# A change to a kernel

A Trainium2 kernel in raw Bass. Each change is traced through the code before it is run; then its result is given, and at the end why.

## The kernel

This version passes the check below. Parts that the changes do not touch are left out, as marked.

~~~python
from contextlib import ExitStack
import numpy as np
import concourse.bass as bass
from concourse import mybir
F32 = mybir.dt.float32
F32R = mybir.dt.float32r
I32 = mybir.dt.int32
ALU = mybir.AluOpType
ACT = mybir.ActivationFunctionType
P = 128
B = 8
L = 2048
C = 512
CT = C // P
N = 2 * L
N1 = 64
N2 = 32
T = 16
SLOTS = 64
# ... lines 20 to 22 left out
GB = B + 1
# ... lines 24 to 26 left out
SUB = 4
Q = T // SUB
BR = 32
D = 4
EARLY = 2
def stage_matrices():
    n1 = np.arange(N1)[:, None, None]
    n2 = np.arange(N2)[None, :, None]
    k1 = np.arange(SLOTS)[None, None, :]
    ang = 2 * np.pi * (((n1 * N2 + n2) * k1) % N) / N
    sign = np.where(n1[:, :, 0] % 2 == 0, 1.0, -1.0)
    s1 = np.zeros((N1, N2, SLOTS, 2))
# ... lines 39 to 47 left out
    s4 = np.zeros((SLOTS, 2, N2, N1))
    a4 = ang.transpose(2, 1, 0)
    s4[:, 0] = 2 * np.cos(a4) / N
    s4[:, 1] = -2 * np.sin(a4) / N
    s4[0, 0] = 1.0 / N
    s4[0, 1] = sign.T / N
    m = np.arange(N2)
    a = 2 * np.pi * ((m[:, None] * m[None, :]) % N2) / N2
    c, s = np.cos(a), np.sin(a)
    fwd = np.zeros((2, N2, 2, N2))
    fwd[0, :, 0], fwd[1, :, 0] = c, s
    fwd[0, :, 1], fwd[1, :, 1] = -s, c
    inv = np.zeros((2, N2, 2, N2))
    inv[0, :, 0], inv[1, :, 0] = c, -s
    inv[0, :, 1], inv[1, :, 1] = s, c
    half = N2 // 2
    fsp = np.zeros((2, N2, 2, N2))
    isp = np.zeros((2, N2, 2, N2))
# ... lines 66 to 72 left out
    for k in range(half):
        b = 2 * np.pi * m * (k + 0.5) / N2
# ... lines 75 to 87 left out
    R = 2 * N2
# ... lines 89 to 97 left out
    t_, h_, n_ = np.meshgrid(np.arange(T), np.arange(2), np.arange(N1), indexing="ij")
    ramp = (n_ * N2 + h_ * T + t_ + 1) / BR
    return {
        "pos": np.linspace(0.0, 1.0, L).astype(np.float32).reshape(1, L),
        "ramp": ramp.astype(np.float32).reshape(1, L),
        "s1": s1.reshape(N1, 2, T, ROWS).transpose(1, 0, 2, 3).reshape(P, T, ROWS).astype(np.float32),
        "s1x": s1x.reshape(1, ROWS).astype(np.float32),
        "s4": s4.reshape(ROWS, N2, N1).astype(np.float32),
        "mid": mid.astype(np.float32),
        "ident": np.eye(P, dtype=np.float32),
# ... lines 108 to 110 left out
def pipelined(eng, outer, tiles, stages):
    fill = max(lag for _, lag in stages)
    def step(i, s, last):
        for stage, lag in stages:
            t = s - lag
            if t >= tiles and not last:
                stage(i + 1, t - tiles)
            elif 0 <= t < tiles:
                stage(i, t)
    for s in range(fill):
        step(0, s, False)
    def one_pass(i, last):
        for s in range(fill, tiles + fill):
            step(i, s, last)
    one_pass(0, False)
    with eng.Fori(1, outer - 1) as i:
        one_pass(i, False)
    one_pass(outer - 1, True)
def old(b, t, n):
    return not (isinstance(b, int) and b * T + t < n)
def hyena_adapter_kernel(nc, x, in_w, in_b, short_w, short_b, fw1, fb1, fw2, fb2, fw3, fb3,
                         out_w, out_b, w_ad, b_ad, ids, weights, consts, out):
    ctx = ExitStack()
    spec1 = nc.dram_tensor("spec1", [ROWS * N2, B, C], F32, kind="Internal").ap()
    spec_f = nc.dram_tensor("spec_f", [ROWS * N2, C], F32, kind="Internal").ap()
    spec3 = nc.dram_tensor("spec3", [ROWS * N2, B, C], F32, kind="Internal").ap()
# ... lines 137 to 144 stand in the diff
        pe.matmul(out_ps, w_hi, d_hi, start=first, stop=False)
        pe.matmul(out_ps, w_hi, d_lo, start=False, stop=False)
        return pe.matmul(out_ps, w_lo, d_hi, start=False, stop=last)
    def prep(fc):
        with ExitStack() as st:
            def sb(name, shape, dt=F32):
                return st.enter_context(nc.sbuf_tensor(name, shape, dt))
            def ps(name, shape):
                return st.enter_context(nc.psum_tensor(name, shape, F32))
            LP = L + 2
            TQ = L // C
            HR = 4
# ... lines 157 to 184 left out
            wraw = sb("wraw", [P, 2, 3 * C])
# ... lines 186 to 230 left out
            block = st.enter_context(nc.Block())
# ... lines 232 to 234 left out
            def _(sp):
                sp.dma_start(w1c[:], fw1.rearrange("a (p b) -> p (a b)", b=1)).then_inc(net_in, 16)
                sp.dma_start(b1c[:], fb1.rearrange("(p b) -> p b", b=1)).then_inc(net_in, 16)
                sp.dma_start(pos, consts["pos"].partition_broadcast(64)).then_inc(net_in, 16)
# ... lines 239 to 242 left out
                sp.dma_start(ramp[:], consts["ramp"].partition_broadcast(2 * BR)).then_inc(w3_in, 16)
                sp.dma_start(tapr[:], short_w.rearrange("(o c) a w -> o (c a w)", o=1).partition_broadcast(P)).then_inc(taps_in, 16)
                sp.dma_start(sbr[:], short_b.rearrange("(a c) -> a c", a=1).partition_broadcast(P)).then_inc(taps_in, 16)
                sp.dma_start(s1[:], consts["s1"]).then_inc(mats_in, 16)
                sp.dma_start(s1x[:], consts["s1x"]).then_inc(mats_in, 16)
                sp.dma_start(bv3[:], in_b.rearrange("(a c) -> a c", a=1).partition_broadcast(P)).then_inc(consts_in, 16)
                sp.dma_start(fc["ident"][:], consts["ident"]).then_inc(consts_in, 16)
                for h in range(2):
                    sp.dma_start(fc["xg0"][h * N1:(h + 1) * N1], by_tile(x[0])[h, :, 0:SUB, :]).then_inc(fc["x_in"][0], 16)
                for kt in range(2):
                    sp.dma_start(wraw[:, kt], in_w[kt * P:(kt + 1) * P, :]).then_inc(w_in[kt], 16)
                for t in range(T):
# ... lines 255 to 260 left out
                    if t in (3, 6):
                        kt = 2 + (3, 6).index(t)
                        sp.wait_ge(w_low, 2 * (kt - 1))
                        sp.dma_start(wraw[:, kt % 2], in_w[kt * P:(kt + 1) * P, :]).then_inc(w_in[kt % 2], 16)
# ... lines 265 to 271 left out
                sp.wait_ge(fc["x_in"][0], 32)
            @block.gpsimd
            def _(pool):
# ... lines 275 to 282 left out
                def s1_lows(k):
                    part = slice(k * (T // 4), (k + 1) * (T // 4))
                    pool.wait_ge(s1_high, k + 1)
                    pool.tensor_tensor(fc["s1l"][:, part], s1[:, part], fc["s1h"][:, part].bitcast(F32), ALU.subtract).then_inc(s1_low, 1)
# ... lines 287 to 295 left out
            def _(act):
# ... lines 297 to 313 left out
                for e in range(T + LAG):
# ... lines 315 to 323 left out
                    if e in HIGH_AT:
                        kt = HIGH_AT.index(e)
                        rows = wraw[:, kt % 2].rearrange("p (c w) -> p c w", w=3)
                        act.wait_ge(w_in[kt % 2], 16 * (kt // 2 + 1))
                        act.activation(fc["wvh"][:, kt], rows[:, :, 0], ACT.Copy).then_inc(w_high, 1)
                        act.activation(fc["wgh"][:, kt], rows[:, :, 2], ACT.Copy).then_inc(w_high, 1)
                    if e in S1_AT:
                        k = S1_AT.index(e)
                        part = slice(k * (T // 4), (k + 1) * (T // 4))
                        act.activation(fc["s1h"][:, part], s1[:, part], ACT.Copy).then_inc(s1_high, 1)
            @block.tensor
            def _(pe):
# ... lines 336 to 346 left out
                def filter_rows(e):
# ... lines 348 to 350 left out
                    for h in range(2):
                        cols = h2[:, e + h * T:e + h * T + (N1 - 1) * N2 + 1:N2]
                        pe.matmul(pA[e % 2][h * N1:(h + 1) * N1, :], cols, w3s[:], start=True, stop=False)
                    pe.matmul(pA[e % 2][:], inside_r[:, where], b3hl[:], start=False, stop=True).then_inc(H_ps, 1)
                def sums(t):
                    if t >= 2:
                        pe.wait_ge(e1_done, t - 1)
                    for h in range(2):
                        cols = cum[:, t + h * T:t + h * T + (N1 - 1) * N2 + 1:N2]
                        pe.matmul(pE[t % 2][h * N1:(h + 1) * N1, :], cols, w3s[:], start=True, stop=False)
                    pe.matmul(pE[t % 2][:], ramp_r[:, t * P:(t + 1) * P], b3hl[:], start=False, stop=True).then_inc(c_ps, 1)
                def stage1(t):
# ... lines 363 to 366 left out
                    for h in range(2):
                        half = slice(h * N1, (h + 1) * N1)
# ... lines 369 to 386 left out
            def _(dve):
# ... lines 388 to 392 left out
                low = slice(BR, 2 * BR)
                dve.tensor_tensor(b3hl[low], b3s[low], b3hl[low].bitcast(F32), ALU.subtract).then_inc(bias_low, 1)
# ... lines 395 to 399 left out
                dve.tensor_copy(fc["bvr"][:], bias[:, 0]).then_inc(b_rows, 1)
                dve.tensor_copy(fc["bgr"][:], bias[:, 2]).then_inc(b_rows, 1)
                dve.wait_ge(taps_in, 32)
                tap = tapr[:].rearrange("p (c w) -> p w c", w=3)
                def w_lows(kt):
                    rows = wraw[:, kt % 2].rearrange("p (c w) -> p c w", w=3)
                    dve.wait_ge(w_high, 2 * kt + 2)
                    dve.tensor_tensor(fc["wvl"][:, kt], rows[:, :, 0], fc["wvh"][:, kt].bitcast(F32), ALU.subtract).then_inc(w_low, 1)
                    dve.tensor_tensor(fc["wgl"][:, kt], rows[:, :, 2], fc["wgh"][:, kt].bitcast(F32), ALU.subtract).then_inc(w_low, 1)
                for t in range(T):
# ... lines 410 to 416 left out
                        dve.wait_ge(s1_ps, t - GR + 1)
                    dve.tensor_tensor(g[:, k], H[:, t % HR], tap[:, 0], ALU.mult).then_inc(tap0, 1)
                    if t >= 1:
                        dve.wait_ge(g_done, t)
                    dve.tensor_tensor(gx[:], H[:, (t + 1) % HR], tap[:, 1], ALU.mult).then_inc(tap1, 1)
                    dve.wait_ge(tap0, t + 1)
                    dve.wait_ge(tap1, t + 1)
                    dve.tensor_tensor(gx[:], g[:, k], gx[:], ALU.add).then_inc(tap01, 1)
                    dve.wait_ge(tap01, t + 1)
                    dve.wait_ge(tap2, t + 1)
                    dve.tensor_tensor(g[:, k], gx[:], gy[:, t % 4], ALU.add).then_inc(g_done, 1)
                    if t == 0:
# ... lines 429 to 435 stand in the diff
            def ps(name, shape=(P, C)):
                return st.enter_context(nc.psum_tensor(name, list(shape), F32))
            s1h, s1l, wvh, wvl, wgh, wgl = (fc[k] for k in ("s1h", "s1l", "wvh", "wvl", "wgh", "wgl"))
            ident, bvr, bgr = fc["ident"], fc["bvr"], fc["bgr"]
            gto = sb("gto", [P, 2, SUB, C])
            xg, x_in = (fc["xg0"], sb("xg1", [P, SUB, C])), fc["x_in"]
            xn = sb("xn", [P, 2, C])
            nth = sb("nth", [P, 2, CT, P], F32R)
            ntl = sb("ntl", [P, 2, CT, P], F32R)
            v = sb("v", [P, 2, C])
            vh = sb("vh", [P, 2, C], F32R)
# ... lines 447 to 455 stand in the diff
            mv = sb("fmv", [P, 2, SUB, 2])
            rstd = sb("frstd", [P, 2, SUB])
            shift = sb("fshift", [P, 2, SUB])
            power = sb("fpower", [P, SUB])
            eps = sb("feps", [P, SUB])
            minus = sb("fminus", [P, SUB])
            psT = [ps("psT0"), ps("psT1")]
            psV = ps("psV")
            psG = ps("psG")
            psS = [ps(f"psS{i}", (P, 2, C)) for i in range(2)]
            ids_in = sem("f_ids_in")
# ... lines 467 to 473 stand in the diff
            x_free = sem("f_x_free")
            bn_step = sem("f_bn_step")
            mv_done = sem("f_mv_done")
            pow_step = sem("f_pow_step")
            norm_ready = sem("f_norm_ready")
            xn_done = sem("f_xn_done")
            t_ps = sem("f_t_ps")
            nt_hi = sem("f_nt_hi")
            nt_lo = sem("f_nt_lo")
            v_ps = sem("f_v_ps")
            v_done = sem("f_v_done")
            v0_out = sem("f_v0_out")
# ... lines 486 to 489 left out
            s_stored, g_stored = mc["s_stored"], mc["g_stored"]
            g_ps = sem("f_g_ps")
            g_out = sem("f_g_out")
            block = st.enter_context(nc.Block())
            MIX = CT + 1
            def tile_no(b, t):
                return b * T + t
            def group_no(b, t):
                return b * Q + t // SUB
            @block.sync
            def _(sp):
                sp.dma_start(wgt[:], weights.rearrange("(a n) -> a n", a=1).partition_broadcast(P)).then_inc(ids_in, 16)
                sp.dma_start(idst[:], ids.rearrange("(a n) -> a n", a=1)).then_inc(ids_in, 16)
                def load_adapter(b, t):
                    if t != 1:
                        return
                    if isinstance(b, int) and b == 0:
                        sp.wait_ge(ids_in, 32)
                    which = sp.value_load(idst[0:1, b:b + 1] if isinstance(b, int) else idst[0:1, bass.ds(b, 1)],
                                          min_val=0, max_val=NADAPT - 1)
                    if old(b, t, T):
                        sp.wait_ge(ad_used, MIX * b)
                    sp.dma_start(ad_load[:], w_ad[bass.ds(which, 1)].rearrange("a (t p) d -> (a p) t d", p=P)).then_inc(ad_in, 16)
                    sp.dma_start(adb_load[:], b_ad[bass.ds(which, 1)].partition_broadcast(P)).then_inc(ad_in, 16)
                def load_x(b, t):
                    if t % SUB or (isinstance(b, int) and b == 0 and t == 0):
                        return
                    slot = (t // SUB) % 2
                    sp.wait_ge(x_free, group_no(b, t) + 1)
                    for h in range(2):
                        sp.dma_start(xg[slot][h * N1:(h + 1) * N1], by_tile(x[b])[h, :, t:t + SUB, :]).then_inc(x_in[slot], 16)
                def save_v0(b, t):
# ... lines 522 to 524 left out
                def store(b, t):
                    if t % SUB != SUB - 1:
                        return
                    slot = (t // SUB) % 2
                    sp.wait_ge(s_out, tile_no(b, t) + 1)
                    rows = spec1.rearrange("(r h t) b c -> b h r t c", h=2, t=T)[b]
                    for h in range(2):
                        sp.dma_start(rows[h, :, t - SUB + 1:t + 1, :], s1o[:, slot, h]).then_inc(s_stored[slot], 16)
                def store_gate(b, t):
                    if t % SUB != SUB - 1:
                        return
                    slot = (t // SUB) % 2
                    sp.wait_ge(g_out, tile_no(b, t) + 1)
                    sp.sem_inc(passed_sp, 1)
                    sp.dma_start(gate_d[b, t // SUB], gto[:, slot].rearrange("p t c -> p (t c)")).then_inc(g_stored[slot], 16)
                def load_first_groups(b, t):
                    if not (isinstance(b, int) and b == B - 1 and t in (2, 5)):
                        return
                    g = (2, 5).index(t)
                    if g == 0:
# ... lines 545 to 560 stand in the diff
                def norm(b, t):
                    slot = (t // SUB) % 2
                    act.wait_ge(norm_ready, group_no(b, t) + 1)
                    if old(b, t, 2):
                        act.wait_ge(t_ps, tile_no(b, t) - 1)
                    op = act.activation(xn[:, t % 2], xg[slot][:, t % SUB], ACT.Identity,
                                        bias=shift[:, slot, t % SUB:t % SUB + 1],
                                        scale=rstd[:, slot, t % SUB:t % SUB + 1])
                    op.then_inc(xn_done, 1)
                def nt_high(b, t):
                    act.wait_ge(t_ps, tile_no(b, t) + 1)
                    if old(b, t, 2):
                        act.wait_ge(g_ps, tile_no(b, t) - 1)
                    act.activation(nth[:, t % 2], psT[t % 2][:].rearrange("p (k r) -> p k r", k=CT), ACT.Copy).then_inc(nt_hi, 1)
# ... lines 575 to 579 left out
                def s_copy(b, t):
                    slot = (t // SUB) % 2
                    act.wait_ge(s_ps, tile_no(b, t) + 1)
                    if t % SUB == 0 and old(b, t, 2 * SUB):
                        act.wait_ge(s_stored[slot], 32 * (b * (Q // 2) + t // (2 * SUB)))
                    act.activation(s1o[:, slot, :, t % SUB], psS[t % 2][:], ACT.Copy).then_inc(s_out, 1)
# ... lines 586 to 589 left out
                pipelined(act, B, T, [(s_pair, 5), (nt_high, 3), (v_high, 4), (norm, 1)])
            @block.gpsimd
            def _(pool):
# ... lines 593 to 595 left out
                pool.memset(ad_sum[:], 0.0).then_inc(ad_clear, 1)
                pool.memset(adb_sum[:], 0.0).then_inc(ad_clear, 1)
                pool.wait_ge(power_set, 3)
                def scalars(b, t):
                    if t % SUB:
                        return
                    slot = (t // SUB) % 2
# ... lines 603 to 606 left out
                    pool.tensor_tensor(rstd[:, slot], mv[:, slot, :, 1], eps[:], ALU.add).then_inc(pow_step, 1)
                    pool.tensor_tensor(shift[:, slot], mv[:, slot, :, 0], minus[:], ALU.mult).then_inc(pow_step, 1)
                    pool.wait_ge(pow_step, 3 * n + 2)
                    pool.tensor_tensor(rstd[:, slot], rstd[:, slot], power[:], ALU.pow).then_inc(pow_step, 1)
                    pool.wait_ge(pow_step, 3 * n + 3)
                    pool.tensor_tensor(shift[:, slot], shift[:, slot], rstd[:, slot], ALU.mult).then_inc(norm_ready, 1)
# ... lines 613 to 615 left out
                pipelined(pool, B, T, [(scalars, 0), (v_low, 4)])
            @block.tensor
            def _(pe):
                def turn(b, t):
# ... lines 620 to 622 left out
                    for kt in range(CT):
                        mm = pe.transpose(psT[t % 2][:, kt * P:(kt + 1) * P], xn[:, t % 2, kt * P:(kt + 1) * P], ident[:])
                    mm.then_inc(t_ps, 1)
                def project_v(b, t):
# ... lines 627 to 629 left out
                    for kt in range(CT):
                        mm = mm3(pe, psV[:], nth[:, t % 2, kt], ntl[:, t % 2, kt], wvh[:, kt], wvl[:, kt],
                                 kt == 0, kt == CT - 1)
                    mm.then_inc(v_ps, 1)
                def project_g(b, t):
                    if old(b, t, 1):
                        pe.wait_ge(g_out, tile_no(b, t))
                    for kt in range(CT):
                        mm = mm3(pe, psG[:], nth[:, t % 2, kt], ntl[:, t % 2, kt], wgh[:, kt], wgl[:, kt],
                                 kt == 0, kt == CT - 1)
                    mm.then_inc(g_ps, 1)
                def stage1(b, t):
# ... lines 642 to 644 left out
                    lo, hi = slice(0, N1), slice(N1, P)
# ... lines 646 to 660 left out
                pipelined(pe, B, T, [(stage1_pair, 5), (turn_pair, 2), (project_v, 4), (project_g, 4)])
            @block.vector
            def _(dve):
                dve.sem_inc(x_free, 2)
                def moments(b, t):
                    if t % SUB:
                        return
                    slot = (t // SUB) % 2
                    n = group_no(b, t)
                    dve.wait_ge(x_in[slot], 32 * (b * (Q // 2) + t // (2 * SUB) + 1))
                    for i in range(SUB):
                        dve.bn_stats(stats[:, slot, i], xg[slot][:, i]).then_inc(bn_step, 1)
# ... lines 673 to 676 left out
                    for i in range(SUB):
                        dve.bn_aggr(mv[:, slot, i], stats[:, slot, i]).then_inc(mv_done, 1)
                def nt_low(b, t):
                    dve.wait_ge(nt_hi, tile_no(b, t) + 1)
                    dve.tensor_tensor(ntl[:, t % 2], psT[t % 2][:].rearrange("p (k r) -> p k r", k=CT),
# ... lines 682 to 691 left out
                def g_bias(b, t):
                    slot = (t // SUB) % 2
                    dve.wait_ge(g_ps, tile_no(b, t) + 1)
                    if t % SUB == 0 and old(b, t, 2 * SUB):
                        dve.wait_ge(g_stored[slot], 16 * (b * (Q // 2) + t // (2 * SUB)))
                    dve.tensor_tensor(gto[:, slot, t % SUB], psG[:], bgr[:], ALU.add).then_inc(g_out, 1)
                def mix(b, t):
                    if t >= MIX:
                        return
                    dve.wait_ge(ad_in, 32 * (b + 1))
                    dve.wait_ge(ad_clear, 2)
                    if old(b, t, 1):
                        dve.wait_ge(ad_used, MIX * b + t)
                    if isinstance(b, int) and b == 0:
                        dve.wait_ge(ids_in, 32)
                    w = wgt[:, b:b + 1] if isinstance(b, int) else wgt[:, bass.ds(b, 1)]
                    src, dst = (adb_load[:], adb_sum[:]) if t == CT else (ad_load[:, t], ad_sum[:, t])
                    dve.scalar_tensor_tensor(dst, src, w, dst, ALU.mult, ALU.add).then_inc(ad_used, 1)
                pipelined(dve, B, T, [(nt_low, 3), (v_bias, 4), (moments, 0), (g_bias, 4), (mix, 9)])
    def middle(bc, mc):
        with ExitStack() as st:
            def sb(name, shape, dt=F32):
                return st.enter_context(nc.sbuf_tensor(name, shape, dt))
            def ps(name, shape):
                return st.enter_context(nc.psum_tensor(name, shape, F32))
            RA = 2
            RM = 4
            R2 = 2 * N2
            PAIRS = B // 2
            mats, xin, wo = mc["mats"], mc["xin"], mc["wide"]
            spec = sb("m_spec", [P, 2, 2, KG, C])
# ... lines 723 to 729 stand in the diff
            low = sem("m_low")
            x_in = [sem(f"m_x_in{i}") for i in range(2)]
            last_in = [sem(f"m_last_in{i}") for i in range(2)]
            a_ps = sem("m_a_ps")
            f_ps = sem("m_f_ps")
            f_done = sem("m_f_done")
            m_done = sem("m_m_done")
            w_ps = sem("m_w_ps")
            w_out = sem("m_w_out")
            stored = bc["spec_stored"]
            block = st.enter_context(nc.Block())
            GS = 2 + PAIRS
# ... lines 742 to 749 left out
            def at_first(i, s, groups=1):
                return isinstance(i, int) and i == 0 and s // GS < groups
            def rows_of(spec_dram, g):
                if isinstance(g, int):
# ... lines 754 to 756 left out
            def _(sp):
                for slot in range(2):
                    sp.wait_ge(mc["s_stored"][slot], 32 * B * Q // 2)
                for g in range(2):
                    sp.dma_start(xin[:, g, B - 1], rows_of(spec1, g)[:, B - 1]).then_inc(last_in[g], 16)
                for slot in range(2):
                    sp.wait_ge(mc["g_stored"][slot], 16 * B * Q // 2)
                def load(i, s):
                    if s % GS or at_first(i, s, 2):
                        return
                    par = s // GS
                    sp.wait_ge(a_ps, (group(i, s) - 1) * PAIRS)
                    sp.dma_start(xin[:, par, B], rows_of(spec_f, group(i, s))).then_inc(x_in[par], 16)
                    sp.dma_start(xin[:, par, 0:B], rows_of(spec1, group(i, s))).then_inc(x_in[par], 16)
                def load_w(i, s):
# ... lines 772 to 791 stand in the diff
                    sp.dma_start(bc["fin"][:, t], spec3.rearrange("(r h t) b c -> b t r h c", h=2, t=T)[0, t]).then_inc(bc["f_in"][t], 16)
            @block.gpsimd
            def _(pool):
                pool.wait_ge(high, 1)
                pool.tensor_tensor(bc["wol"][:], wraw[:], bc["woh"][:].bitcast(F32), ALU.subtract).then_inc(low, 1)
            @block.tensor
            def _(pe):
                pe.wait_ge(mc["mats_in"], 16)
                def forward(i, s):
                    par, k = s // GS, s % GS
                    first = at_first(i, s)
                    g = group(i, s)
                    if k == 0:
                        if at_first(i, s, 2):
                            pe.wait_ge(mc["early_in"][par], 32)
# ... lines 807 to 813 left out
                    else:
                        if k == GS - 1 and at_first(i, s, 2):
# ... lines 816 to 823 left out
                    for q in range(2):
                        for slot in range(KG):
                            mm = pe.matmul(psA[k % RA][half[q], slot, :], w[half[slot]],
                                           xin[half[slot], par, B if k < 2 else 2 * (k - 2) + q, :], start=True, stop=True)
                    mm.then_inc(f_ps if k < 2 else a_ps, 1)
                def inverse(i, s):
                    pair = s % GS - 2
                    n = pair_no(i, s)
                    first = at_first(i, s)
                    if not (first and pair < 2):
                        pe.wait_ge(w_out, n - 1)
                    for part in range(2):
# ... lines 836 to 839 left out
                        for slot in range(KG):
                            for q in range(2):
                                mm = pe.matmul(psW[pair % 2][half[slot], q, :], ws[slot][half[q]],
                                               m[half[q], pair % RM, part, slot, :],
# ... lines 844 to 851 left out
                pipelined(pe, GROUPS // 2, S, [(forward, 0), (inverse_early, 2), (inverse_last, 3)])
            @block.scalar
            def _(act):
                def spectrum(i, s):
# ... lines 856 to 859 left out
                    if not at_first(i, s, 2):
                        act.wait_ge(m_done, 2 * (group(i, s) - 1) * PAIRS)
                    act.activation(spec[:, s // GS, k], psA[k][:], ACT.Copy).then_inc(f_done, 1)
                def out_copy(i, s):
# ... lines 864 to 866 left out
                    if pair == 0 and at_first(i, s, 2):
                        act.wait_ge(mc["s_stored"][par], 32 * B * Q // 2)
                    if pair % 2 == 0 and not at_first(i, s, 2):
# ... lines 870 to 878 left out
                def out_last(i, s):
                    if s % GS == GS - 1:
                        out_copy(i, s)
                def w_high(i, s):
                    if isinstance(i, int) and i > 0 and s == GS:
                        act.wait_ge(w_in, 16)
                        act.activation(bc["woh"][:], wraw[:], ACT.Copy).then_inc(high, 1)
                pipelined(act, GROUPS // 2, S, [(spectrum, 0), (out_early, 2), (out_last, 3), (w_high, 3)])
            @block.vector
            def _(dve):
                def product(i, s):
                    par, k = s // GS, s % GS
                    if k < 2:
                        return
                    n = pair_no(i, s)
                    dve.wait_ge(a_ps, n + 1)
                    for part in range(2):
                        if k == 2:
                            dve.wait_ge(f_done, 2 * group(i, s) + part + 1)
                        if part == 0 and not at_first(i, s):
# ... lines 899 to 913 stand in the diff
            ol = sb("b_ol", [P, 2, C], F32R)
            y = sb("b_y", [P, 2, C])
            z = sb("b_z", [P, 2, C])
            yb = sb("b_yb", [P, D, C])
            zh = sb("b_zh", [P, 2, C], F32R)
            zl = sb("b_zl", [P, 2, C], F32R)
            v0 = sb("b_v0", [P, B, C])
            edge_b = sb("b_edge_b", [P, T - EARLY, 2, C])
            stats = sb("b_stats", [P, 6])
            mv = sb("b_mv", [P, 2])
            rstd = sb("b_rstd", [P, 2])
            shift = sb("b_shift", [P, 2])
# ... lines 926 to 933 left out
            edge_in, v0_in, f_in, g_in, x_in = (bc[k] for k in ("edge_in", "v0_in", "f_in", "g_in", "x_in"))
# ... lines 935 to 962 left out
            out_stored = [sem(f"b_out_stored{i}") for i in range(D)]
            block = st.enter_context(nc.Block())
            def no(b, t):
                return b * T + t
            def early(b, t):
                return isinstance(b, int) and b == 0 and t < EARLY
            def edge(q, t):
                return edge_a[:, t, q] if t < EARLY else edge_b[:, t - EARLY, q]
            TURN_AT = (1, 3)
            def turned_at(b, t):
                if isinstance(b, int) and b == 0 and t in TURN_AT:
# ... lines 974 to 976 left out
            def _(sp):
                def load_edges(b, t):
                    if not (isinstance(b, int) and b == 0) or t < EARLY:
                        return
                    if t == EARLY:
                        for par in range(2):
                            sp.wait_ge(bc["spec_stored"][1][par], 16 * GROUPS // 2)
                    for q in range(2):
                        sp.dma_start(edge(q, t), edge_f[q][:, t * C:(t + 1) * C]).then_inc(edge_in[t], 16)
                def load_v0(b, t):
                    if isinstance(b, int) and b == 0 and t >= T - B + 1:
                        k = t - (T - B)
                        sp.dma_start(v0[:, k], first_v[k].rearrange("(a c) -> a c", a=1).partition_broadcast(P)).then_inc(v0_in, 16)
                def load_conv(b, t):
# ... lines 991 to 994 left out
                    sp.dma_start(fin[:, t % 2], spec3.rearrange("(r h t) b c -> b t r h c", h=2, t=T)[b, t]).then_inc(f_in[t % 2], 16)
                def load_gate(b, t):
# ... lines 997 to 1000 left out
                    sp.dma_start(gin[:, t % 2], gate_d[b, t // SUB].rearrange("p (s c) -> s p c", s=SUB)[t % SUB]).then_inc(g_in[t % 2], 16)
                def load_x(b, t):
                    if early(b, t):
                        return
                    if old(b, t, D):
                        sp.wait_ge(y_done, no(b, t) - D + 1)
                    for h in range(2):
                        sp.dma_start(xin[h * N1:(h + 1) * N1, t % D], by_tile(x[b])[h, :, t]).then_inc(x_in[t % D], 16)
                pipelined(sp, B, T, [(load_conv, 0), (load_edges, 0), (load_gate, 0), (load_x, 0), (load_v0, 0)])
            @block.gpsimd
            def _(pool):
                pool.memset(power[:], -0.5).then_inc(power_set, 1)
# ... lines 1013 to 1019 stand in the diff
                        pool.wait_ge(z_done, no(b, t) - 1)
                    r, m = rstd[:, t % 2:t % 2 + 1], shift[:, t % 2:t % 2 + 1]
                    pool.tensor_tensor(r, mv[:, 1:2], eps[:], ALU.add).then_inc(pow_step, 1)
                    pool.tensor_tensor(m, mv[:, 0:1], minus[:], ALU.mult).then_inc(pow_step, 1)
                    pool.wait_ge(pow_step, 3 * no(b, t) + 2)
                    pool.tensor_tensor(r, r, power[:], ALU.pow).then_inc(pow_step, 1)
                    pool.wait_ge(pow_step, 3 * no(b, t) + 3)
                    pool.tensor_tensor(m, m, r, ALU.mult).then_inc(norm_ready, 1)
                def correct(b, t):
                    if old(b, t, 2):
                        pool.wait_ge(o_done, no(b, t) - 1)
                    pool.sem_inc(passed_pool, 1)
                    pool.wait_ge(edge_in[t], 32)
                    at_start = isinstance(b, int) and b == 0
                    if t == 0:
                        pool.wait_ge(v0_in, 16 if at_start else 16 * B)
                    v0b = v0_first[:] if at_start else v0[:, b] if isinstance(b, int) else v0[:, bass.ds(b, 1)].rearrange("p a c -> p (a c)")
# ... lines 1037 to 1039 left out
                def bias_y(b, t):
                    pool.wait_ge(y_done, no(b, t) + 1)
                    if old(b, t, D):
                        pool.wait_ge(res_done, no(b, t) - D + 1)
                    pool.tensor_tensor(yb[:, t % D], y[:, t % 2], bfr[:], ALU.add).then_inc(yb_done, 1)
                pipelined(pool, B, T, [(correct, 0), (scalars, 3), (bias_y, 3)])
            @block.scalar
            def _(act):
# ... lines 1048 to 1061 left out
                        act.wait_ge(ff_ps, no(b, t) - 1)
                    act.activation(zh[:, t % 2], psT[:], ACT.Copy).then_inc(z_hi, 1)
                def store(b, t):
                    act.wait_ge(res_done, no(b, t) + 1)
                    for h in range(2):
                        act.dma_start(by_tile(out[b])[h, :, t], res[h * N1:(h + 1) * N1, t % D]).then_inc(out_stored[t % D], 16)
                def w_high(b, t):
                    for d in turned_at(b, t):
                        act.wait_ge(wf_ps, d + 1)
                        act.activation(wfh[:, d], psF[d % 2][:], ACT.Copy).then_inc(wf_hi, 1)
                pipelined(act, B, T, [(z_high, 4), (o_high, 1), (norm, 3), (w_high, 0), (store, 6)])
                for i in range(D):
# ... lines 1074 to 1085 stand in the diff
                            mm = pe.transpose(psF[d % 2][:, ot * P:(ot + 1) * P], res[:, ot, d * P:(d + 1) * P], ident[:])
                        mm.then_inc(wf_ps, 1)
                def conv(b, t):
                    pe.wait_ge(f_in[t % 2], 16 * (b * (T // 2) + t // 2 + 1))
                    if old(b, t, 2):
                        pe.wait_ge(a_done, no(b, t) - 1)
                    for h in range(2):
                        mm = pe.matmul(psC[t % 2][h * N1:(h + 1) * N1, :], s4[:, h * T + t, :], fin[:, t % 2, h, :], start=True, stop=True)
                    mm.then_inc(c_ps, 1)
                def conv_pair(b, t):
                    if t % 2:
                        conv(b, t - 1)
                        conv(b, t)
                def turn_o(b, t):
# ... lines 1100 to 1102 left out
                    for ct in range(CT):
                        mm = pe.transpose(psP[:, ct * P:(ct + 1) * P], o[:, t % 2, ct * P:(ct + 1) * P], ident[:])
                    mm.then_inc(p_ps, 1)
                def project(b, t):
# ... lines 1107 to 1109 left out
                    for ct in range(CT):
                        mm = mm3(pe, psO[t % 2][:], oh[:, t % 2, ct * P:(ct + 1) * P], ol[:, t % 2, ct * P:(ct + 1) * P],
                                 woh[:, ct], wol[:, ct], ct == 0, ct == CT - 1)
                    mm.then_inc(o_ps, 1)
                def turn_z(b, t):
# ... lines 1115 to 1117 left out
                    for ct in range(CT):
                        mm = pe.transpose(psT[:, ct * P:(ct + 1) * P], z[:, t % 2, ct * P:(ct + 1) * P], ident[:])
                    mm.then_inc(t_ps, 1)
                def adapt(b, t):
                    pe.wait_ge(z_lo, no(b, t) + 1)
                    if isinstance(b, int) and b * T + t == 0:
                        pe.wait_ge(wf_lo, CT)
                    if old(b, t, 2):
                        pe.wait_ge(res_done, no(b, t) - 1)
                    for ct in range(CT):
                        mm = mm3(pe, psF[t % 2][:], zh[:, t % 2, ct * P:(ct + 1) * P], zl[:, t % 2, ct * P:(ct + 1) * P],
                                 wfh[:, ct], wfl[:, ct], ct == 0, ct == CT - 1)
                    mm.then_inc(ff_ps, 1)
# ... lines 1131 to 1137 stand in the diff
                        dve.tensor_tensor(wfl[:, d], psF[d % 2][:], wfh[:, d].bitcast(F32), ALU.subtract).then_inc(wf_lo, 1)
                def bias_x(b, t):
                    dve.wait_ge(x_in[t % D], 32 * (b * (T // D) + t // D + 1))
                    dve.tensor_tensor(xin[:, t % D], xin[:, t % D], bor[:], ALU.add).then_inc(xb_done, 1)
                def gate(b, t):
                    dve.wait_ge(corr_done, no(b, t) + 1)
                    dve.wait_ge(c_ps, no(b, t) + 1)
                    dve.tensor_tensor(corr[:, t % 2], psC[t % 2][:], corr[:, t % 2], ALU.add).then_inc(a_done, 1)
                    dve.wait_ge(a_done, no(b, t) + 1)
                    dve.wait_ge(g_in[t % 2], 16 * (b * (T // 2) + t // 2 + 1))
                    if old(b, t, 2):
                        dve.wait_ge(p_ps, no(b, t) - 1)
                    dve.tensor_tensor(o[:, t % 2], corr[:, t % 2], gin[:, t % 2], ALU.mult).then_inc(o_done, 1)
# ... lines 1151 to 1153 left out
                def residual(b, t):
# ... lines 1155 to 1159 left out
                    dve.tensor_tensor(y[:, t % 2], psO[t % 2][:], xin[:, t % D], ALU.add).then_inc(y_done, 1)
# ... lines 1161 to 1170 left out
                def finish(b, t):
                    dve.wait_ge(ff_ps, no(b, t) + 1)
                    dve.wait_ge(yb_done, no(b, t) + 1)
                    if old(b, t, D):
                        dve.wait_ge(out_stored[t % D], 32 * (b * (T // D) + t // D))
                    dve.tensor_tensor(res[:, t % D], psF[t % 2][:], yb[:, t % D], ALU.add).then_inc(res_done, 1)
                pipelined(dve, B, T, [(gate, 1), (residual, 3), (z_low, 4), (o_low, 1), (finish, 5), (bias_x, 0), (w_low, 0)])
    with ExitStack() as st:
        def hold(name, shape, dt=F32):
            return st.enter_context(nc.sbuf_tensor(name, shape, dt))
        fc = {
            "s1h": hold("s1h", [P, T, ROWS], F32R), "s1l": hold("s1l", [P, T, ROWS], F32R),
            "wvh": hold("wvh", [P, CT, C], F32R), "wvl": hold("wvl", [P, CT, C], F32R),
            "wgh": hold("wgh", [P, CT, C], F32R), "wgl": hold("wgl", [P, CT, C], F32R),
            "ident": hold("fident", [P, P]), "bvr": hold("bvr", [P, C]), "bgr": hold("bgr", [P, C]),
            "xg0": hold("xg0", [P, SUB, C]), "x_in": [sem(f"f_x_in{i}") for i in range(2)],
# ... lines 1187 to 1222 stand in the diff
def kernel(**inputs):
    import concourse.bacc as _bacc
    from concourse.bass_utils import run_bass_kernel_spmd as _run
    nc = _bacc.Bacc("TRN2", target_bir_lowering=False, num_devices=1)
    arrays, args, consts = {}, [], {}
    for name in _INS:
        a = np.ascontiguousarray(inputs[name])
        arrays[f"in_{name}_dram"] = a
        args.append(nc.dram_tensor(f"in_{name}_dram", a.shape, mybir.dt.from_np(a.dtype), kind="ExternalInput").ap())
    for name, a in stage_matrices().items():
        a = np.ascontiguousarray(a)
        arrays[f"const_{name}_dram"] = a
        consts[name] = nc.dram_tensor(f"const_{name}_dram", a.shape, mybir.dt.from_np(a.dtype), kind="ExternalInput").ap()
    out = nc.dram_tensor("out_0_dram", (B, L, C), F32, kind="ExternalOutput").ap()
    hyena_adapter_kernel(nc, *args, consts, out)
    r = _run(nc, [arrays], core_ids=[0])
    return r.results[0]["out_0_dram"]
~~~

## The check

Each version is built for the chip and then run in the instruction-level simulator with its race detector on. The run must end, and the outputs must be finite and agree with the reference within bounds. A version can fail by a data race, a semaphore race, a deadlock, NaN or inf, wrong values, a read of memory that it has not written, or a refusal by the build. The simulator fills memory that was never written with NaN and refuses most reads of bytes that still belong to an earlier tile.

## Change 1, to the kernel above

~~~diff
--- before.py
+++ after.py
@@ -137,8 +137,6 @@
     gate_d = nc.dram_tensor("gate_d", [B, Q, P, SUB * C], F32, kind="Internal").ap()
     first_v = nc.dram_tensor("first_v", [B, C], F32, kind="Internal").ap()
     edge_f = nc.dram_tensor("edge_f", [2, P, T * C], F32, kind="Internal").ap()
-    ad_mix = nc.dram_tensor("ad_mix", [P, CT, C], F32, kind="Internal").ap()
-    ad_bias = nc.dram_tensor("ad_bias", [P, C], F32, kind="Internal").ap()
     def sem(name):
         return ctx.enter_context(nc.semaphore(name))
     def mm3(pe, out_ps, w_hi, w_lo, d_hi, d_lo, first, last):
@@ -429,7 +427,7 @@
                         dve.tensor_tensor(g_before[:], H[0:1, 1, :], tap[0:1, 2, :], ALU.mult).then_inc(before_done, 1)
                     if t in LOW_AT:
                         w_lows(LOW_AT.index(t))
-    def front(fc, mc):
+    def front(fc, mc, kept):
         with ExitStack() as st:
             def sb(name, shape, dt=F32):
                 return st.enter_context(nc.sbuf_tensor(name, shape, dt))
@@ -447,9 +445,8 @@
             vl = sb("vl", [P, 2, C], F32R)
             s1o = mc["wide"].rearrange("p s (h t) c -> p s h t c", h=2)
             ad_load = sb("ad_load", [P, CT, C])
-            ad_sum = sb("ad_sum", [P, CT, C])
             adb_load = sb("adb_load", [P, C])
-            adb_sum = sb("adb_sum", [P, C])
+            ad_sum, adb_sum = kept["ad_sum"], kept["adb_sum"]
             wgt = sb("wgt", [P, NIDS])
             idst = sb("idst", [1, NIDS], I32)
             stats = sb("fstats", [P, 2, SUB, 6])
@@ -467,7 +464,6 @@
             ad_in = sem("f_ad_in")
             ad_clear = sem("f_ad_clear")
             ad_used = sem("f_ad_used")
-            ad_stored = sem("f_ad_stored")
             power_set = sem("f_power_set")
             passed = sem("f_passed")
             passed_sp = sem("f_passed_sp")
@@ -545,16 +541,11 @@
                         for slot in range(2):
                             sp.wait_ge(s_stored[slot], 32 * (B - 1) * Q // 2)
                         sp.dma_start(mc["mats"][:], consts["mid"]).then_inc(mc["mats_in"], 16)
+                        sp.dma_start(kept["s4"][:], consts["s4"]).then_inc(kept["s4_in"], 16)
                     rows = slice(g * P, (g + 1) * P)
                     sp.dma_start(mc["xin"][:, g, B], spec_f[rows]).then_inc(mc["early_in"][g], 16)
                     sp.dma_start(mc["xin"][:, g, 0:B - 1], spec1[rows, 0:B - 1]).then_inc(mc["early_in"][g], 16)
-                def store_mix(b, t):
-                    if isinstance(b, int) and b == B - 1 and t == MIX:
-                        sp.wait_ge(ad_used, MIX * B)
-                        sp.dma_start(ad_mix, ad_sum[:]).then_inc(ad_stored, 16)
-                        sp.dma_start(ad_bias, adb_sum[:]).then_inc(ad_stored, 16)
-                pipelined(sp, B, T, [(load_x, 0), (save_v0, 5), (load_adapter, 6), (store_gate, 8), (store, 9), (store_mix, 11), (load_first_groups, 11)])
-                sp.wait_ge(ad_stored, 32)
+                pipelined(sp, B, T, [(load_x, 0), (save_v0, 5), (load_adapter, 6), (store_gate, 8), (store, 9), (load_first_groups, 11)])
                 sp.wait_ge(v0_out, 16 * B)
             @block.scalar
             def _(act):
@@ -723,7 +714,7 @@
             m = sb("m_m", [P, RM, 2, KG, C])
             psA = [ps(f"m_psA{i}", [P, KG, C]) for i in range(RA)]
             psW = [ps(f"m_psW{i}", [P, 2, C]) for i in range(2)]
-            wraw = bc["res"]
+            wraw = bc["xin"]
             passed = sem("m_passed")
             w_in = sem("m_w_in")
             high = sem("m_high")
@@ -772,20 +763,17 @@
                     if isinstance(i, int) and i > 0 and s == 0:
                         sp.dma_start(wraw[:], out_w.rearrange("(k p) c -> p k c", p=P)).then_inc(w_in, 16)
                 pipelined(sp, GROUPS // 2, S, [(load, 0), (load_w, 0)])
-                sp.dma_start(bc["s4"][:], consts["s4"]).then_inc(bc["s4_in"], 16)
                 sp.dma_start(bc["v0_first"][:], first_v[0].rearrange("(a c) -> a c", a=1).partition_broadcast(P)).then_inc(bc["v0_in"], 16)
                 for t in range(EARLY):
                     for q in range(2):
                         sp.dma_start(bc["edge_a"][:, t, q], edge_f[q][:, t * C:(t + 1) * C]).then_inc(bc["edge_in"][t], 16)
                 sp.dma_start(bc["bor"][:], out_b.rearrange("(a c) -> a c", a=1).partition_broadcast(P)).then_inc(bc["rows_in"], 16)
-                sp.dma_start(bc["bfr"][:], ad_bias).then_inc(bc["rows_in"], 16)
                 sp.dma_start(bc["ident"][:], consts["ident"]).then_inc(bc["ident_in"], 16)
+                sp.wait_ge(low, 1)
                 for t in range(EARLY):
                     sp.dma_start(bc["gin"][:, t], gate_d[0, t // SUB].rearrange("p (s c) -> s p c", s=SUB)[t % SUB]).then_inc(bc["g_in"][t], 16)
                     for h in range(2):
                         sp.dma_start(bc["xin"][h * N1:(h + 1) * N1, t], by_tile(x[0])[h, :, t]).then_inc(bc["x_in"][t], 16)
-                sp.wait_ge(low, 1)
-                sp.dma_start(wraw[:], ad_mix).then_inc(bc["ad_in"], 16)
                 for par in range(2):
                     sp.wait_ge(stored[0][par], 16 * GROUPS // 2)
                 for t in range(EARLY):
@@ -899,15 +887,16 @@
                             dve.wait_ge(w_ps, n - RM + 1)
                         dve.tensor_tensor(m[:, (k - 2) % RM, part], psA[k % RA][:], spec[:, par, part], ALU.mult).then_inc(m_done, 1)
                 pipelined(dve, GROUPS // 2, S, [(product, 0)])
-    def back(bc):
+    def back(bc, kept):
         with ExitStack() as st:
             def sb(name, shape, dt=F32):
                 return st.enter_context(nc.sbuf_tensor(name, shape, dt))
             def ps(name):
                 return st.enter_context(nc.psum_tensor(name, [P, C], F32))
-            s4, woh, wol, wfh, wfl, v0_first, bor, bfr, ident = (
-                bc[k] for k in ("s4", "woh", "wol", "wfh", "wfl", "v0_first", "bor", "bfr", "ident"))
-            edge_a, fin, gin, xin, res = (bc[k] for k in ("edge_a", "fin", "gin", "xin", "res"))
+            s4, res, bfr = kept["s4"], kept["ad_sum"], kept["adb_sum"]
+            woh, wol, wfh, wfl, v0_first, bor, ident = (
+                bc[k] for k in ("woh", "wol", "wfh", "wfl", "v0_first", "bor", "ident"))
+            edge_a, fin, gin, xin = (bc[k] for k in ("edge_a", "fin", "gin", "xin"))
             corr = sb("b_corr", [P, 2, C])
             o = sb("b_o", [P, 2, C])
             oh = sb("b_oh", [P, 2, C], F32R)
@@ -1013,7 +1002,7 @@
                 pool.memset(eps[:], EPS).then_inc(power_set, 1)
                 pool.memset(minus[:], -1.0).then_inc(power_set, 1)
                 pool.wait_ge(power_set, 3)
-                pool.wait_ge(bc["rows_in"], 32)
+                pool.wait_ge(bc["rows_in"], 16)
                 def scalars(b, t):
                     pool.wait_ge(mv_done, no(b, t) + 1)
                     if old(b, t, 2):
@@ -1074,12 +1063,10 @@
                     act.wait_ge(out_stored[i], 32 * B * T // D)
             @block.tensor
             def _(pe):
-                pe.wait_ge(bc["s4_in"], 16)
+                pe.wait_ge(kept["s4_in"], 16)
                 pe.wait_ge(bc["ident_in"], 16)
                 def turn_w(b, t):
                     for d in turned_at(b, t):
-                        if d == 0:
-                            pe.wait_ge(bc["ad_in"], 16)
                         if d >= 2:
                             pe.wait_ge(wf_lo, d - 1)
                         for ot in range(CT):
@@ -1131,7 +1118,7 @@
                 pipelined(pe, B, T, [(conv_pair, 0), (turn_w, 0), (adapt, 5), (turn_z, 4), (turn_o, 1), (project, 2)])
             @block.vector
             def _(dve):
-                dve.wait_ge(bc["rows_in"], 32)
+                dve.wait_ge(bc["rows_in"], 16)
                 def w_low(b, t):
                     for d in turned_at(b, t):
                         dve.wait_ge(wf_hi, d + 1)
@@ -1187,36 +1174,39 @@
         }
         prep(fc)
         both = ExitStack()
-        def hold_right(name, shape, dt=F32):
-            return both.enter_context(nc.sbuf_tensor(name, shape, dt, side="right"))
-        hold_right("right_pad", [P, 8])
+        def hold_right(name, shape, dt=F32, until=both):
+            return until.enter_context(nc.sbuf_tensor(name, shape, dt, side="right"))
+        hold_right("right_pad", [P, 8], until=ctx)
+        kept = {
+            "ad_sum": hold_right("ad_sum", [P, CT, C], until=ctx), "adb_sum": hold_right("adb_sum", [P, C], until=ctx),
+            "s4": hold_right("b_s4", [P, N2, N1], until=ctx), "s4_in": sem("b_s4_in"),
+        }
         mc = {
             "xin": hold_right("m_xin", [P, 2, GB, C]), "mats": hold_right("mats", [P, 20 * N2]),
             "wide": hold_right("wide_out", [P, 2, B, C]),
             "s_stored": [sem(f"f_s_stored{i}") for i in range(2)], "g_stored": [sem(f"f_g_stored{i}") for i in range(2)],
             "mats_in": sem("m_mats_in"), "early_in": [sem(f"m_early_in{i}") for i in range(2)],
         }
-        front(fc, mc)
+        front(fc, mc, kept)
     with ExitStack() as st:
         def hold(name, shape, dt=F32):
             return st.enter_context(nc.sbuf_tensor(name, shape, dt))
         bc = {
-            "s4": hold("b_s4", [P, N2, N1]),
             "woh": hold("woh", [P, CT, C], F32R), "wol": hold("wol", [P, CT, C], F32R),
             "wfh": hold("wfh", [P, CT, C], F32R), "wfl": hold("wfl", [P, CT, C], F32R),
-            "v0_first": hold("b_v0_first", [P, C]), "bor": hold("bor", [P, C]), "bfr": hold("bfr", [P, C]),
+            "v0_first": hold("b_v0_first", [P, C]), "bor": hold("bor", [P, C]),
             "ident": hold("b_ident", [P, P]),
             "fin": hold("b_fin", [P, 2, 2, C]), "gin": hold("b_gin", [P, 2, C]), "xin": hold("b_xin", [P, D, C]),
-            "edge_a": hold("b_edge_a", [P, EARLY, 2, C]), "res": hold("b_res", [P, D, C]),
+            "edge_a": hold("b_edge_a", [P, EARLY, 2, C]),
             "spec_stored": [[sem(f"m_stored{k}{i}") for i in range(2)] for k in range(2)],
-            "s4_in": sem("b_s4_in"), "v0_in": sem("b_v0_in"), "rows_in": sem("b_rows_in"), "ident_in": sem("b_ident_in"),
-            "ad_in": sem("b_ad_in"), "edge_in": [sem(f"b_edge_in{i}") for i in range(T)],
+            "v0_in": sem("b_v0_in"), "rows_in": sem("b_rows_in"), "ident_in": sem("b_ident_in"),
+            "edge_in": [sem(f"b_edge_in{i}") for i in range(T)],
             "f_in": [sem(f"b_f_in{i}") for i in range(2)], "g_in": [sem(f"b_g_in{i}") for i in range(2)],
             "x_in": [sem(f"b_x_in{i}") for i in range(D)],
         }
         middle(bc, mc)
         both.close()
-        back(bc)
+        back(bc, kept)
 _INS = ['L0_attn_x', 'L0_attn_in_proj_w', 'L0_attn_in_proj_b', 'L0_attn_short_w', 'L0_attn_short_b', 'L0_attn_fw1',
         'L0_attn_fb1', 'L0_attn_fw2', 'L0_attn_fb2', 'L0_attn_fw3', 'L0_attn_fb3', 'L0_attn_out_w', 'L0_attn_out_b',
         'L0_ffn_W', 'L0_ffn_b', 'L0_ffn_ids', 'L0_ffn_weights']
~~~

### Trace

1. Hunks in order.
   - The DRAM tensors `ad_mix` and `ad_bias` go.
   - `front` and `back` take `kept`. `ad_sum` and `adb_sum` leave front's own stack for the right side.
   - Semaphore `ad_stored`, `store_mix` and `sp.wait_ge(ad_used, MIX * B)` go. The s4 DMA moves into `load_first_groups`.
   - Middle: `wraw` becomes `bc["xin"]`. The s4, `bfr` and `ad_mix` loads go, and `wait_ge(low, 1)` moves ahead of the gin and xin loads.
   - Back: `res`, `bfr` and `s4` come from `kept`. `rows_in` is waited at 16, and the `ad_in` wait goes.
   - Allocation: `right_pad` and `kept` live until `ctx`. `bc` loses s4 (8192 B), `bfr` (2048 B) and `res` (8192 B).

2. Semaphore totals. `rows_in` now has only the `bor` DMA, so 16, and both waits ask 16. `s4_in` gets 16 once, at b = 7, t = 2, and PE waits for 16. `ad_in`'s only wait left with its increment. These counts balance.

3. Mixed weights. `mix` writes `ad_sum` on DVE in front, and PE transposes it as `res` in back. The last write of `ad_sum` is `mix(7, 3)`, and the removed wait was `ad_used` 40. Does anything still order it? The blocks lie between them. In the passing code `wvl` for kt = 3 is written by DVE in prep under the prep-local `w_low` and read by PE in front. Sync's printed waits on it reach only 4 of 8, so compute of one block is likely ordered before the next by the block boundary. No DMA touches `ad_sum` now. `finish` overwrites `res[:, 0]` only after `ff_ps`, which follows `adapt(0, 0)` and its `wait_ge(wf_lo, CT)`, by which time all four transposes are consumed. This closes.

4. `wraw` in `bc["xin"]`: shape [P, 4, C] for both. The DMA gives `w_in` 16, ACT copies and raises `high`, Pool subtracts and raises `low`. Sync waits for `low` 1 before it loads xin slots 0 and 1, and back's slots 2 and 3 are loaded later on the same engine. No cycle appears: `low` needs ACT's last pass, whose inputs were issued by `load` before that wait. Closed by `sp.wait_ge(low, 1)`.

5. Front space, in bytes.
   - fc: 16384 + 32768 + 512 + 4096 + 8192 = 61952.
   - Front: `gto` 16384, `xg1` 8192, six buffers of 4096 = 24576, `ad_load` 8192, `adb_load` 2048, sum 59392. Small ones come to about 432 if NIDS is 8.
   - Right: 32 + 18432 + 36864 + 2560 + 32768 = 90656.
   - Total is about 212432, against about 208 KiB by the Trainium skill's "SBUF size". It fits, narrowly; NIDS is not printed.

6. Middle space. bc is 32768 + 4096 + 512 + 8192 + 4096 + 8192 + 8192 = 66048. KG is 2: `psA` needs 2·KG banks, `psW` takes 4, and there are 8. So `spec` is 16384 and `m` is 32768. With 90656 on the right the total is 205856, which fits. Back is about 199200 plus small tensors, and it fits too.

7. The left stack has shifted, so which old bytes lie under middle's own tensors? Left offsets in front: fc takes 0 to 61952, `gto` slot 0 is 61952 to 70144, slot 1 is 70144 to 78336, `xg1` ends at 86528. Before the change bc ended at 84480, so `spec` started above `gto`. Under `gto` lay only parts of `xin`, `edge_a` and `res`, which sync fills after its `g_stored` waits. Now bc ends at 66048. `spec` is 66048 to 82432: `spec[:, 0, 0]` is 66048 to 70144, within `gto` slot 0, and `spec[:, 0, 1]` is 70144 to 74240, within slot 1.

8. Who still reads `gto` at that point? `store_gate` (lag 8) issues `sp.dma_start(gate_d[b, t // SUB], gto[:, slot]...)` for b = 7, t = 11 at step 131 and for t = 15 at step 135. They raise `g_stored[1]` and then `g_stored[0]` in slot terms t // 4 = 2 and 3. Corrected: t = 11 has t // 4 = 2, slot 0; t = 15 has slot 1. Front's sync then ends with `sp.wait_ge(v0_out, 16 * B)` only. The first wait on the final counts is in middle on sync, `sp.wait_ge(mc["g_stored"][slot], 16 * B * Q // 2)`, that is 256. The engine barrier at a block's end says nothing about sync's unfinished DMAs here: the Trainium skill's DMA page gives the completion semaphore as the only ordering.

9. Does ACT learn of that wait before it writes `spec`? `spectrum(0, 0)` has `if not at_first(i, s, 2)`, which skips `m_done`, and then `act.activation(spec[:, s // GS, k], psA[k][:], ...)`. Its input comes from PE `forward(0, 0)`, which waits for `mats_in` 16 and `early_in[0]` 32. Those DMAs are issued at step 125 of front, before the gate store of step 135. `last_in` is waited only at k = GS − 1. `out_copy` waits for `s_stored`, later, and for another buffer. Lines 856 to 859 and 807 to 813 are left out, but the printed sync code in middle increments nothing after its `g_stored` waits except through later DMAs, such as `x_in`, which the first two groups do not use. So ACT's write at k = 1 is unordered with the slot 1 store's read, and k = 0 with slot 0's.

10. Other middle tensors: `m` is 82432 to 115200, over `xg1` and compute buffers. The loads into `xg1` were awaited by `moments`, and those into `ad_load` by `mix`. No other open DMA lies there. The s4 DMA crosses the block boundary but owns its bytes until `s4_in`.

11. Weighing. The moved weights, the `xin` reuse and the counts hold, and space appears to fit. The shrunken bc slides `m_spec` down onto `gto` while the last gate stores may still be reading it, and no printed wait orders ACT's first two spectrum copies after them. The forecast is a race report between the DMA read of `gto` and the ACT write of `m_spec`, early in middle. The narrow front total is the lesser risk.

Verdict before the run: it fails with a data race (chance of passing: 12 in 100).

### Result

The version failed with a data race.

~~~text
RaceCondition: Single-core race (core 0)
WRITE(m_spec) without proper synchronization with prior op READ(gto) that updates f_g_stored0 to 256, but this WRITE only waited on f_g_stored0 >= 240. The prior op is SDMA packets on HWDGE queue of SP (qSPDynamicHW) engines 0,1,2,3,4,5,6,7,8,9,10,11,12,13,14,15 (#252 on engine 0).
Prior Instruction I-1161 :  SP DMACopy out=[dt.float32@gate_d_set+7864320:[[2048, 128], [1, 2048]]] in=[dt.float32@gto_set:[[4096, 128], [1, 2048]]] queue=qSPDynamicHW mode=Copy oob_is_err=True cce_op=AluOpType.bypass single_packet=False ant_dge_precooked=True  update:S[f_g_stored0]+=16
Current Instruction I-5528 : ACT Activation wait:S[m_f_ps]>=1 out=[dt.float32@m_spec_set:[[4096, 128], [1, 1024]]] in=[dt.float32@m_psA0_set:[[1024, 128], [1, 1024]], 0, 1, 0] func=ActivationFunctionType.Copy  update:S[m_f_done]++1
~~~

## Trying a fix

Steps 7 to 9 found this: I-5528 writes `spec[:, 0, 0]` over slot 0 of `gto`, still read by I-1161, with `f_g_stored0` known only to 240 of 256. ACT must wait for both final counts, since its second copy meets slot 1 likewise.

~~~diff
--- before.py
+++ after.py
@@ -848,4 +848,7 @@
                     if not at_first(i, s, 2):
                         act.wait_ge(m_done, 2 * (group(i, s) - 1) * PAIRS)
+                    if at_first(i, s):
+                        for slot in range(2):
+                            act.wait_ge(mc["g_stored"][slot], 16 * B * Q // 2)
                     act.activation(spec[:, s // GS, k], psA[k][:], ACT.Copy).then_inc(f_done, 1)
                 def out_copy(i, s):
~~~

Each slot gets 16 stores of 16, so 256 is reachable and was issued in front; no cycle arises. ACT's later copies follow the waits in order, and `m` starts above `gto`. No bytes are added. Back's own tensors and the freed right side both move down 18432 bytes, so their overlap is unchanged. The remaining risk is a second overlap in left-out lines, which the early stop may have hidden. Chance of passing: 86 in 100.

The patched version passed the check.

The run confirms that the race is gone and no second fault was hidden; the patched version was not run on a chip. The patch cures the fault, since ACT itself awaits both final counts before `m_spec` is written. It adds a little more order than needed: the first copy also waits for slot 1, which it does not touch. The third copy, into `spec[:, 1, 0]` at 74240 to 78336, lies over slot 1 as the second does; it follows the same waits in ACT's order.

## Why change 1 failed

The rule that decides it: the full count of a DMA's completion semaphore, awaited by the writing engine or passed on to it, orders an engine's write after the DMA's read. The full count of a later DMA on the same rings would also do, since its writes come after the earlier reads there, but the message shows that no such order reached ACT. It comes from the message and the Trainium skill's DMA page. Sync's own wait in middle is not passed on to ACT.

The passing kernel was protected by layout: `m_spec` began at 84480, above `gto`, and sync filled the overlapping `xin`, `edge_a` and `res` after its own `g_stored` waits. A chip could store spectrum values in the gate rows; not run.

The trace in hindsight. Steps 7 to 9 decided it: the byte offsets, the stores of t = 11 and 15, and ACT's missing wait. Two false phrases. Step 8's "raise `g_stored[1]` and then `g_stored[0]`" has the order wrong: it is slot 0, then slot 1, as that step itself corrects. Step 3's "No DMA touches `ad_sum` now" holds only for the handover from front: in back the same bytes are `res`, and `store` sends them out with `act.dma_start`. The sums 212432, 205856 and 199200 recount correctly.

Step 9 left lines of `forward` and `spectrum` open; the message settles them. The 1024-element write confirms KG = 2. The failing run got past the build, which settles the narrow front total. Step 3's reliance on the block boundary for `ad_sum` was inferred from the passing code; the patched version keeps that handover and passes.

To carry over. When tensors leave a stack-allocated group, recompute the offsets of everything after it, and for each overlap with the source of an earlier phase's DMA issued by sync or scalar check that the new write comes after that DMA's read: by a count that covers it and that the writing engine has awaited itself or through a chain, or, for a write by a DMA, by the order within one ring.
